# A change to a kernel

A Trainium2 kernel in raw Bass. Each change is traced through the code before it is run; then its result is given, and at the end why.

## The inputs

From the reference program:

~~~python
kernel_name = 'mk_conv_preact_d2_conv_nchw512_r4_0d3fc5'
~~~

The reference program's inputs, by name, type and shape:

~~~text
x: float32 [16, 128, 16, 16]
L0_conv_g_norm: float32 [128]
L0_conv_q_w1: float32 [128, 128]
L0_conv_q_dw: float32 [128, 1, 3, 3]
L0_conv_k_w1: float32 [128, 128]
L0_conv_k_dw: float32 [128, 1, 3, 3]
L0_conv_v_w1: float32 [128, 128]
L0_conv_v_dw: float32 [128, 1, 3, 3]
L0_conv_out_w: float32 [128, 128]
L0_conv_g_out: float32 [128]
L1_conv_w_qkv: float32 [384, 128]
L1_conv_w_dw: float32 [384, 1, 5, 5]
L1_conv_w_pw: float32 [384, 8, 1, 1]
L1_conv_w_proj: float32 [128, 256]
L1_conv_bn_gamma: float32 [128]
L1_conv_bn_beta: float32 [128]
L1_conv_bn_mean: float32 [128]
L1_conv_bn_var: float32 [128]
~~~

## The kernel

This version passes the check below. Parts that the changes do not touch are left out, as marked.

~~~python
from contextlib import ExitStack
import concourse.bass as bass
from concourse import mybir
F32 = mybir.dt.float32
F32R = mybir.dt.float32r
I32 = mybir.dt.int32
ALU = mybir.AluOpType
ACT = mybir.ActivationFunctionType
AX = mybir.AxisListType
P = 128
C = 128
B, HH, WW = 16, 16, 16
NPOS = HH * WW
PAIRS = B // 2
PC = 2 * NPOS
XL, XH = 4, 4
CG = 8
NG = 3 * C // CG
GT = C // CG
NQ = 4
QC = C // NQ
NS = NG // 2
TS = GT // 2
HC = C // 2
UC = NS * CG
US = 256
CHUNK = 8
NC = NS // CHUNK
XQ = 4
QN = B * HH // XQ
GR = (0, 0), (0, 1), (1, 0), (1, 1)
VARIANT = 1, 0, 0, 2
HD0 = 16
HD1 = 8
NH1 = C // HD1
K0, K1 = 3, 5
PITCH = 8
PAD = 16
# ... lines 39 to 42 left out
ROW_QUAD = 0, 1, 3, 2
GN1 = ((0, 2, 8), (2, 5, 10), (5, 8, 13))
KV_AT = 320
TSLOTS = 4
EPS = 1e-5
ATT_EPS = 1e-15
RSQRT_MAGIC = 1595932665.0
N0, N1 = -0.703952253, 0.703952253 * 2.38924456
H0, H1, H2 = 0.375, -1.25, 1.875
def conv_blocks_kernel(nc, x, g_norm, q_w1, q_dw, k_w1, k_dw, v_w1, v_dw, out_w, g_out,
                       w_qkv, w_dw, w_pw, w_proj, bn_gamma, bn_beta, bn_mean, bn_var, out):
    ctx = ExitStack()
    with ctx:
        def sb(name, shape, dt=F32):
            return ctx.enter_context(nc.sbuf_tensor(name, shape, dt))
        def sem(name):
            return ctx.enter_context(nc.semaphore(name))
# ... lines 60 to 68 left out
        zrow0 = cpos0[0:CG, 0:n0]
        zrow1 = xres[0:CG].rearrange("p i n -> p (i n)")[:, 0:n1]
        dwst1 = cpos0[0:CG, n0:n0 + NG * K1 * K1]
        dwst0 = cpos0[0:CG, n0 + NG * K1 * K1:n0 + NG * (K1 * K1 + K0 * K0)]
# ... lines 73 to 77 left out
        wpt = sb("wpt", [P, 2, C])
        w1q = sb("w1q", [P, C])
        pw = sb("pw", [P, NS, CG])
        ident = sb("ident", [P, P])
        mean4 = sb("mean4", [P, P])
# ... lines 83 to 87 left out
        vecs = sb("vecs", [P, 6])
        bn_inv = sb("bn_inv", [P, 1])
        bn_bias = sb("bn_bias", [P, 1])
        gstats = sb("gstats", [P, B, 6])
        gmv = sb("gmv", [P, B, 2])
        gtmp = sb("gtmp", [P, 3, B])
        newt = sb("newt", [P, 3, B])
        gn_s = sb("gn_s", [P, B])
# ... lines 96 to 110 left out
        staging = rings[:, 3:5].rearrange("p r s n -> p (r s n)")
        wst = [staging[:, n * C:(n + 1) * C] for n in range(10)]
        wproj = staging[:, 7 * C:9 * C]
        pwrep = staging[:, 10 * C:13 * C].rearrange("p (t x c) -> p t x c", t=3, x=WW)
        pwst = staging[:, 13 * C:13 * C + 3 * CG].rearrange("p (t c) -> p t c", t=3)
        with nc.sbuf_tensor("cin", [P, NC, XH, XQ, CHUNK, QN], F32) as cin:
# ... lines 117 to 122 left out
        banks = ctx.enter_context(nc.psum_tensor("bank", [P, 8, 512], F32))
        bank = [banks[:, n, :] for n in range(8)]
        gn_sums = bank[0], bank[4], bank[7]
        s_x = [sem(f"x_quarter{n}_loaded") for n in range(4)]
# ... lines 127 to 133 stand in the diff
        s_r1 = sem("tap_rows1_in_dram")
        s_t0 = sem("taps0_shifted")
        s_t1 = sem("taps1_shifted")
        s_pool = sem("pool_chain")
        s_ident = sem("identity_ready")
        s_const = sem("block_masks_ready")
        s_mask = sem("small_masks_ready")
        s_bnw = sem("bn_folded")
        s_wt = sem("weights_transposed")
        s_wte = sem("weights_out_of_psum")
# ... lines 144 to 149 stand in the diff
        s_xg0 = sem("a_first_xg_second_image_ready")
        s_xgt = sem("a_xg_transposed")
# ... lines 152 to 156 left out
        s_qkv = sem("qkv_unit_done")
        s_cin = sem("conv_in_unit_ready")
# ... lines 159 to 164 stand in the diff
        s_qm = sem("a_q_max_ready")
        s_qs = sem("a_q_shifted")
# ... lines 167 to 185 left out
        s_q1 = sem("b_q_ready")
# ... lines 187 to 204 left out
        def tile(t, xl):
            return t[:, xl * P:(xl + 1) * P]
# ... lines 207 to 216 left out
        def quad(n):
            return slice(QC * n, QC * (n + 1))
# ... lines 219 to 222 left out
        def half(n):
            return slice(HC * n, HC * (n + 1))
# ... lines 225 to 237 left out
        def odd_quads(queue, g, r, to, q, done):
            frm = to - 1 if r == 0 else (to + 1) % XH
            queue.dma_start(cin[quad(2 * g + r), :, to, q], cin[quad(2 * g + 1 - r), :, frm, q]).then_inc(done, 16)
# ... lines 241 to 251 stand in the diff
            sp.dma_start(rows1, zrow1).then_inc(s_r1, 16)
            def spread(rows, ks, done):
                size = NS * ks * PITCH
                for g in range(2):
                    for r in range(2):
                        for l in range(XL):
                            o = PAD + g * size + ks // 2 - 2 - l + 4 * (1 - r)
                            at = QC * (2 * g + r) + CG * l
                            sp.dma_start(taps[at:at + CG, 0:size], rows[:, o:o + size]).then_inc(done, 16)
            def odd_quads_of_block(b):
                for q in range(XQ - 1):
                    sp.wait_ge(s_cin, 2 * PAIRS * b + 4 * (q + 1))
                    for to in (1, 3):
# ... lines 265 to 271 stand in the diff
                        both_odd_quads(sp, g, r, c)
            sp.wait_ge(s_r0, 16)
            spread(rows0, K0, s_t0)
            odd_quads_of_block(0)
            sp.wait_ge(s_r1, 16)
            sp.wait_ge(s_tn, NS)
            spread(rows1, K1, s_t1)
            odd_quads_of_block(1)
            for i in range(PAIRS):
                for b in range(2):
                    sp.wait_ge(s_y, 2 * i + b + 1)
                    sp.dma_start(out[2 * i + b].rearrange("c h w -> c (h w)"),
                                 ring_b[:, i % 2, b * NPOS:(b + 1) * NPOS]).then_inc(s_out[i % 2], 16)
            for n in range(2):
                sp.wait_ge(s_out[n], 16 * PAIRS)
        @block.gpsimd
        def _(pool):
            g = nc.gpsimd
            links = [0]
            def link(ins):
                links[0] += 1
                ins.then_inc(s_pool, 1)
                pool.wait_ge(s_pool, links[0])
            g.memset(mean4[:, :], 1.0 / 4)
            link(g.memset(ident[:, :], 0.0))
            g.affine_select(out=ident[:, :], in_=ident[:, :], compare_op=ALU.not_equal, fill=1.0,
                            base=0, pattern=[[-1, P]], channel_multiplier=1).then_inc(s_ident, 1)
            def block_diagonal(m, w):
                mw = m[:, :].rearrange("p (n w) -> p n w", w=w)
                link(g.affine_select(out=mw, in_=mw, compare_op=ALU.is_ge, fill=0.0, base=0,
                                     pattern=[[-w, P // w], [0, w]], channel_multiplier=1))
# ... lines 303 to 314 stand in the diff
                pool.wait_ge(s_lmv, n + 1)
                if n >= 1:
                    pool.wait_ge(s_ln, n)
                link(g.tensor_scalar(y.bitcast(I32), w.bitcast(I32), -0.5, RSQRT_MAGIC, ALU.mult, ALU.add))
                link(g.tensor_tensor(out=t, in0=y, in1=y, op=ALU.mult))
# ... lines 320 to 330 left out
                g.tensor_tensor(out=ln_b[:, n % 2, :], in0=less, in1=scale, op=ALU.mult).then_inc(s_ln, 1)
            for i in range(PAIRS):
                layernorm(i)
            def band(n, ks, weight):
                if n >= TSLOTS:
                    pool.wait_ge(s_grp, n - TSLOTS + 1)
                src = taps[:, 0:NS * ks * PITCH].rearrange("p (s k n) -> p s k n", s=NS, k=ks)[:, n % NS]
                dst = tband[:, n % TSLOTS, 0:ks * 3 * QC].rearrange("p (k v z) -> p k v z", k=ks, v=3)[:, :, 0]
                g.tensor_tensor(out=dst.rearrange("p k (x o) -> p k x o", o=CG),
                                in0=src[:, :, 0:XL].unsqueeze(3).broadcast_to([P, ks, XL, CG]),
                                in1=weight.unsqueeze(1).unsqueeze(1).broadcast_to([P, ks, XL, CG]),
                                op=ALU.mult).then_inc(s_tn, 1)
# ... lines 343 to 346 left out
            def q_shift(n):
                pool.wait_ge(s_qm, n + 1)
                g.tensor_tensor(out=heads_q(n), in0=heads_q(n), in1=over_heads(qmax, n),
                                op=ALU.subtract).then_inc(s_qs, 1)
            def q_scale(n):
                pool.wait_ge(s_qr, n + 1)
                g.tensor_tensor(out=heads_q(n), in0=heads_q(n), in1=over_heads(qsum, n),
                                op=ALU.mult).then_inc(s_qn, 1)
# ... lines 355 to 360 stand in the diff
                    q_shift(m // 2)
                m = n - 16
# ... lines 363 to 378 left out
            for i in range(PAIRS):
# ... lines 380 to 382 left out
                if i == 2:
                    pool.wait_ge(s_t1, 16 * WW)
                    pool.wait_ge(s_wte, 2)
# ... lines 386 to 394 left out
        def _(act):
            a = nc.scalar
            for n, w in enumerate((q_w1, k_w1, v_w1, out_w)):
                act.dma_start(wst[n], w).then_inc(s_w0, 16)
            act.dma_start(vecs[:, 0:1], g_norm.rearrange("(c a) -> c a", a=1)).then_inc(s_w0, 16)
            for t, w in enumerate((q_dw, k_dw, v_dw)):
                n = GT * K0 * K0
                act.dma_start(dwst0[:, t * n:(t + 1) * n].rearrange("c (g k) -> c g k", g=GT),
# ... lines 403 to 414 stand in the diff
            act.wait_ge(s_w0, 16 * 5)
            a.activation(w0t[:, :], bank[0][:, 0:3 * C], ACT.Copy, scale=vecs[:, 0:1])
            a.mul(owt[:, :], bank[0][:, 3 * C:4 * C], 0.5).then_inc(s_wte, 1)
            def normed(n, src, dst):
# ... lines 419 to 435 left out
            def xn(i):
# ... lines 437 to 439 left out
                a.copy(ring_c[:, i % 2, :], bank[2][:, :]).then_inc(s_xn, 1)
            act.wait_ge(s_gn, 1)
            xg(0)
            for step in range(PAIRS + 2):
                if step + 1 < PAIRS:
                    if step + 1 == PAIRS // 2:
                        act.wait_ge(s_gn, 2)
                    xg(step + 1)
                if 0 <= step - 2 < PAIRS:
# ... lines 449 to 456 stand in the diff
                act.wait_ge(s_tn, n + 1)
                dst = tband[:, n % TSLOTS, 0:ks * 3 * QC].rearrange("p (k v z) -> p k v z", k=ks, v=3)
                for e in range(2):
                    last = a.activation(dst[:, :, 1 + e], dst[:, :, 0], ACT.Copy, scale=row_edge[:, e:e + 1])
                last.then_inc(s_tb, 1)
# ... lines 462 to 477 stand in the diff
                                  natural(xin[:, (2 * i + b) * NPOS:(2 * i + b + 1) * NPOS]))
                last.then_inc(s_xp, 1)
            act.wait_ge(s_r1, 16)
            for n in range(NS):
                if n >= TSLOTS:
# ... lines 483 to 498 left out
            def q_out(i):
                if i >= 2:
                    act.wait_ge(s_o, i - 1)
                a.copy(ring_b[:, i % 2, :], bank[1][:, :]).then_inc(s_qc, 1)
            def k_out(i):
# ... lines 504 to 506 left out
                a.copy(ring_c[:, i % 2, :], bank[2][:, :]).then_inc(s_kp, 1)
            def tanh(i):
                act.wait_ge(s_o, i + 1)
                if i >= 2:
# ... lines 511 to 516 stand in the diff
            def xg1(i):
                act.wait_ge(s_gn, 3 + [i < i1 for i0, i1, _ in GN1].index(True))
# ... lines 519 to 526 left out
            def front1(i):
                act.wait_ge(s_cx, PAIRS) if i < 2 else act.wait_ge(s_kv, i - 1)
                act.wait_ge(s_o, PAIRS) if i < 2 else act.wait_ge(s_v1, i - 1)
                for n in range(2):
                    act.wait_ge(s_cin, 2 * (PAIRS + i) + n + 1)
                    at = slice(n * PC // 2, (n + 1) * PC // 2)
                    ps = unit(n)
                    a.activation(ring_c[:, i % 2, at].rearrange("p (l c) -> p l c", l=XL),
                                 ps[:, :, HC:2 * HC], ACT.Relu)
                    a.copy(ring_b[:, i % 2, at].rearrange("p (l c) -> p l c", l=XL),
                           ps[:, :, 2 * HC:3 * HC]).then_inc(s_vr, 1)
            def raw_q_out(i):
                act.wait_ge(s_qp, i + 1)
                act.wait_ge(s_pr, PAIRS) if i < 2 else act.wait_ge(s_num, i - 1)
                a.activation(ring_d[:, i % 2, :].rearrange("p (b n y) -> p b n y", b=2, y=HH),
                             bank[4][:, :].rearrange("p (n y b) -> p b n y", b=2, y=HH), ACT.Relu).then_inc(s_q1, 1)
            def q_out1(n):
                act.wait_ge(s_qt1, n + 1)
                act.wait_ge(s_num, PAIRS + n - 1)
                to = ring_d[:, n % 2, :].rearrange("p (b l h y) -> p b l h y", b=2, l=XL, h=XH)
                frm = bank[3][:, :].rearrange("p (l h y b) -> p b l h y", l=XL, h=XH, b=2)
# ... lines 548 to 551 left out
            def half_out(i):
                act.wait_ge(s_ot, i + 1)
                a.copy(half0[:, i, :], bank[7][:, :]).then_inc(s_half, 1)
            for step in range(FRONT1 + PAIRS + 4):
# ... lines 556 to 570 left out
                if 0 <= n < PAIRS:
# ... lines 572 to 578 stand in the diff
                    for k in range(2):
                        edges(NS + TSLOTS + k, K1)
            def k_relu(i):
                if i == 0:
                    act.wait_ge(s_ce, NS + 2 * TS)
# ... lines 584 to 595 left out
            def half1_out(i):
# ... lines 597 to 599 left out
                a.copy(half1[:, i % 2, :], bank[7][:, :]).then_inc(s_half, 1)
# ... lines 601 to 607 left out
        def _(dve):
            v = nc.vector
            links = [0]
            def link(ins, meanwhile=None):
                links[0] += 1
                n = links[0]
                ins.then_inc(s_chain, 1)
# ... lines 615 to 623 stand in the diff
                link(v.scalar_tensor_tensor(out=y, in0=t, scalar=N1 / N0, in1=y, op0=ALU.add, op1=ALU.mult), work)
                link(v.tensor_tensor(t, y, y, ALU.mult), work)
                link(v.scalar_tensor_tensor(out=t, in0=t, scalar=N0 * N0, in1=w, op0=ALU.mult, op1=ALU.mult), work)
# ... lines 627 to 648 stand in the diff
                                     op=ALU.add, axis=AX.XY))
                for e in range(2):
                    last = v.tensor_reduce(row_edge[:, e:e + 1],
                                           ident[:, :].rearrange("p (g m) -> p g m", g=2)[:, :, 48 * e:48 * e + 16],
                                           op=ALU.add, axis=AX.XY)
                link(last)
# ... lines 655 to 687 stand in the diff
                if xl == 0:
# ... lines 689 to 691 left out
                return v.bn_stats(lstats[:, xl, :], tile(src, xl))
            def moments(n, src, work, begun=0):
# ... lines 694 to 702 left out
                v.tensor_scalar(lnw[:, n % 2, 1, :], lmv[:, :, 0], -1.0, None, ALU.mult).then_inc(s_lmv, 1)
            def conv_in(n, i, ps):
                o = i % 2 * QN // 2
                v.transpose(cin[:, :, 2 * n, i // 2, :, o:o + QN // 2],
                            ps[:, :, 0:UC].rearrange("p l (s c) -> p s l c", c=CG)).then_inc(s_cin, 1)
            def x_stats(b0, b1):
                for b in range(b0, b1):
                    if b % 4 == 0:
# ... lines 711 to 724 stand in the diff
                    def convert(n, i=step - 3):
                        dve.wait_ge(s_qkv, 2 * i + n + 1)
                        conv_in(n, i, unit(2 + n))
                    work = [lambda n=n: convert(n) for n in range(2)]
                if step < PAIRS:
# ... lines 730 to 745 stand in the diff
                    g = 2 * (n % TS) + q
                    to, frm = cpos[n % NS // TS], bank[set_banks(n) + q]
                    if paired(n):
                        for x in range(2):
                            last = v.transpose(to[half(x), :, :, g * CG:(g + 1) * CG],
# ... lines 751 to 761 left out
            def k_max(i):
                dve.wait_ge(s_kq, i + 1)
                v.tensor_reduce(kneg[:, 2 * i:2 * i + 2],
                                bank[0][:, :].rearrange("p (n y b) -> p b n y", b=2, y=HH),
# ... lines 766 to 773 stand in the diff
                if m >= 0 and m % 2 == 0 and m // 2 < NQ:
# ... lines 775 to 788 left out
            def silu(i):
                dve.wait_ge(s_th, i + 1)
                v.scalar_tensor_tensor(out=ring_d[:, i % 2, :], in0=ring_d[:, i % 2, :], scalar=1.0,
                                       in1=bank[4][:, :], op0=ALU.add, op1=ALU.mult).then_inc(s_sl, 1)
            def x1(i):
                dve.wait_ge(s_zt, i + 1)
                dve.wait_ge(s_xp, i + 1)
                v.scalar_tensor_tensor(out=xres[:, i, :], in0=bank[7][:, :], scalar=vecs[:, 1:2],
                                       in1=xres[:, i, :], op0=ALU.mult, op1=ALU.add).then_inc(s_x1, 1)
# ... lines 798 to 805 left out
            def kv_mask(n):
# ... lines 807 to 812 left out
                v.tensor_tensor(ctxm[:, n % 2, :, C:C + NH1],
                                mask8[:, :].rearrange("p (h d) -> p h d", d=HD1)[:, :, 0].unsqueeze(1).broadcast_to([P, 2, NH1]),
                                kv[:, :, QC:QC + 1].broadcast_to([P, 2, NH1]), ALU.mult).then_inc(s_kvm, 1)
# ... lines 816 to 830 left out
            for step in range(FRONT1 + PAIRS + 1):
                work = []
                n = step - FRONT1
                if 0 <= step - 6 < PAIRS:
                    work.append(lambda: x1(step - 6))
                begun = 0
                for c, (i0, i1, at) in enumerate(GN1[:2]):
                    if step == at + 1 + (c == 0):
                        if 0 <= step - 4 < PAIRS:
# ... lines 840 to 846 stand in the diff
                    left()
                if 0 <= step - 3 < PAIRS:
# ... lines 849 to 854 stand in the diff
                    k_max(step)
                for c, (i0, i1, at) in enumerate(GN1[:2]):
                    if step == at:
                        gn_variance(2 + c, 2 * i0, 2 * (i1 - i0), gn_sums[c])
# ... lines 859 to 867 left out
                i0, i1, at = GN1[2]
# ... lines 869 to 877 stand in the diff
            dve.wait_ge(s_kv, PAIRS - 1)
            for b in range(2):
                last = v.tensor_scalar(ring_v[:, 0, b, :, 0:QC], blocks(cpos[2][:, 0].rearrange("p x c -> p (x c)")),
                                       mask_b[:, b:b + 1], None, ALU.mult)
            last.then_inc(s_vfirst, 1)
            def y(i):
# ... lines 884 to 886 left out
                for b in range(2):
                    v.tensor_tensor(natural(ring_b[:, i % 2, b * NPOS:(b + 1) * NPOS]),
                                    bank[2][:, b * NPOS:(b + 1) * NPOS].rearrange("p (l h y) -> p l h y", l=XL, h=XH),
                                    image3(xres[:, i, :], b), ALU.add).then_inc(s_y, 1)
# ... lines 891 to 899 left out
        def _(pe):
            t_ = nc.tensor
            def transposes(dst, src):
                for xl in range(XL):
                    last = t_.transpose(tile(dst, xl), src(xl), ident[:, :])
                return last
            def product(dst, stationary, moving, start=True, stop=True):
# ... lines 907 to 913 stand in the diff
                        for r in range(2):
                            x = (XL * (2 * n + r) - 2 + l) % WW
                            at = x % XL * P + x // XL * QC
                            o = l % 2 * US
                            last = product(bank[n0 + 2 * n + l // 2][quad(2 * g + r), o:o + UC], rows[:, at:at + QC],
# ... lines 919 to 923 left out
            pe.wait_ge(s_ident, 1)
# ... lines 925 to 927 left out
            last.then_inc(s_wt, 1)
            pe.wait_ge(s_wte, 1)
# ... lines 930 to 934 left out
            def front_units(i):
                pe.wait_ge(s_xn, i + 1)
                for n in range(2):
# ... lines 938 to 944 stand in the diff
                    i = step
# ... lines 946 to 962 left out
            pe.wait_ge(s_bnw, 1)
            pe.wait_ge(s_w, 16 * 8)
            pe.wait_ge(s_cin, 2 * PAIRS)
# ... lines 966 to 974 stand in the diff
                order = [ks // 2] + [k for k in range(ks) if k != ks // 2]
# ... lines 976 to 978 left out
                elif s >= 4:
# ... lines 980 to 987 stand in the diff
                    for j in (0, 2, 1, 3):
                        o = (3 * k + VARIANT[j]) * QC
                        for g in range(2):
                            at = quad(j if n < NS else ROW_QUAD[j])
                            dst = bank[set_banks(n) + g][at, 0:B * HH].rearrange("p (q i n) -> p q i n", q=XQ, i=2)
                            src = cin[half(g), s // CHUNK, j, :, s % CHUNK].rearrange("p q (i n) -> p q i n", i=2)
# ... lines 994 to 997 left out
            def conv_two_sets(m):
# ... lines 999 to 1002 left out
                if m == 0:
# ... lines 1004 to 1010 stand in the diff
                    for variant, x0, x1 in ((0, 1, 3), (1, 0, 1), (2, 3, 4)):
                        at = (3 * k + variant) * QC
                        for h in range(2):
                            s = 2 * m + h
                            for g in range(2):
                                o = B * HH * (variant == 2)
                                dst = bank[set_banks(NS + 2 * m) + g][quad(2 * h + (variant == 0)), o:o + (x1 - x0) * B * HH]
                                src = cin[half(g), c, x0:x1, :, s % CHUNK].rearrange("p x q (i n) -> p (x q) i n", i=2)
# ... lines 1019 to 1033 left out
            for n in range(NS):
                if n == 2:
                    pe.wait_ge(s_wte, 2)
# ... lines 1037 to 1055 left out
            def attend(i):
# ... lines 1057 to 1059 left out
                    pe.wait_ge(s_sl, i)
                for b in range(2):
# ... lines 1062 to 1067 stand in the diff
                for xl in range(XL):
                    last = product(tile(bank[5 + i % 2], xl), tile(ring_d[:, i % 2, :], xl), owt[:, :])
# ... lines 1070 to 1075 left out
            def qkv1(i):
# ... lines 1077 to 1082 left out
                for n in range(2):
                    if i >= 1:
# ... lines 1085 to 1091 stand in the diff
                    pe.wait_ge(s_ce, 2 * NS - 4)
                else:
                    pe.wait_ge(s_qc1, i)
                transposes(bank[3], lambda xl: cpos[0][:, i, xl]).then_inc(s_qt1, 1)
            def kv_product(n):
# ... lines 1097 to 1112 left out
                for x in range(2 * XL if n < PAIRS else XL):
                    for q in range(NQ):
                        if n < PAIRS:
                            rows, cols = half(q // 2), slice(x * HC + q % 2 * QC, x * HC + q % 2 * QC + QC)
# ... lines 1117 to 1119 left out
                        to = kv_sums(n).rearrange("p b c -> p (b c)")[quad(q)]
# ... lines 1121 to 1123 left out
            def attend1(n):
                pe.wait_ge(s_kvm, n + 1)
                pe.wait_ge(s_q1, n + 1) if n < PAIRS else pe.wait_ge(s_qc1, n - PAIRS + 1)
# ... lines 1127 to 1130 left out
                for b in range(2):
                    for j in range(2):
                        last = product(bank[5 + b][:, j * (C + NH1):(j + 1) * (C + NH1)],
                                       tile(ring_d[:, n % 2, :], 2 * b + j), ctxm[:, n % 2, b, :])
                last.then_inc(s_num, 1)
# ... lines 1136 to 1142 stand in the diff
            def gn_of_block1(c, k):
                i0, i1, _ = GN1[c]
# ... lines 1145 to 1147 left out
            for step in range(FRONT1 + PAIRS + 2):
# ... lines 1149 to 1160 left out
                    context(step - 2)
                if 0 <= step - 1 < PAIRS:
# ... lines 1163 to 1168 stand in the diff
                    gn_of_block1(0, 1)
                if 0 <= n < PAIRS:
# ... lines 1171 to 1191 left out
            pe.wait_ge(s_q1, PAIRS)
# ... lines 1193 to 1241 left out
~~~

## The check

Each version is built for the chip and then run in the instruction-level simulator with its race detector on. The run must end, and the outputs must be finite and agree with the reference within bounds. A version can fail by a data race, a semaphore race, a deadlock, NaN or inf, wrong values, a read of memory that it has not written, or a refusal by the build. The simulator fills memory that was never written with NaN and refuses most reads of bytes that still belong to an earlier tile. The race detector takes semaphore waits and drains, with what follows from them, as order. Queue order serves between TensorE's matmuls and transposes, except in the row-tile case below; on another engine it does not order a compute instruction's write after an earlier compute instruction's read, whatever the distance. It also counts as data races, when nothing orders them, two engines on one PSUM bank and 32-partition quadrant, reads included; two matmuls from different row tiles of one tiling mode into one bank and quadrant; and two Pool instructions in which different Q7 cores both read or both write the same 16 partitions, the cores being counted from each operand's start partition. A wait on an engine's compute instruction covers its earlier compute instructions. Most reads of SBUF or PSUM bytes last written under another tensor's name are refused, padding included.

## Change 1, to the kernel above

~~~diff
--- before.py
+++ after.py
@@ -127,7 +127,6 @@
         s_w0 = sem("block0_weights_loaded")
         s_w = sem("other_weights_loaded")
         s_dw = sem("taps_loaded")
-        s_zero = sem("tap_rows_zeroed")
         s_z0 = sem("tap_rows0_ready")
         s_z1 = sem("tap_rows1_ready")
         s_r0 = sem("tap_rows0_in_dram")
@@ -144,6 +143,7 @@
         s_chain = sem("dve_chain")
         s_gnv = sem("gn_operand_ready")
         s_gnp = sem("gn_product_done")
+        s_gnr = sem("gn_sums_out_of_psum")
         s_gn = sem("gn_ready")
         s_xp = sem("residual_ready")
         s_xg = sem("a_xg_ready")
@@ -159,6 +159,7 @@
         s_tn = sem("inner_band_ready")
         s_tb = sem("band_ready")
         s_da = sem("odd_quads_of_first_quarters")
+        s_odd = sem("last_odd_quads_copied_by_engines")
         s_db = [sem(f"last_odd_quads_of_chunk{n}") for n in range(NC)]
         s_grp = sem("conv_sets_done")
         s_ce = sem("conv_banks_free")
@@ -241,11 +242,21 @@
         def both_odd_quads(queue, g, r, c):
             to, frm = (cin[quad(2 * g + n), c, :, XQ - 1] for n in (r, 1 - r))
             queue.dma_start(to[:, 1:4:2], frm[:, 2::-2] if r else frm[:, 0:3:2]).then_inc(s_db[c], 16)
+        def copied_odd_quads(i, to, g, r):
+            frm = to - 1 if r == 0 else (to + 1) % XH
+            o = i % 2 * QN // 2
+            return (cin[quad(2 * g + n), 0, t, XQ - 1, :, o:o + QN // 2] for n, t in ((r, to), (1 - r, frm)))
         @block.sync
         def _(sp):
             for n in range(4):
                 sp.dma_start(xin[:, n * 1024:(n + 1) * 1024].rearrange("p (b n) -> p b n", b=4),
                              x[4 * n:4 * n + 4].rearrange("b c h w -> c b (h w)")).then_inc(s_x[n], 16)
+            sp.dma_start(staging[:, 4 * C:7 * C].rearrange("p (t c) -> p t c", t=3),
+                          w_qkv.rearrange("(t p) c -> p t c", t=3)).then_inc(s_w, 16)
+            sp.dma_start(wproj, w_proj).then_inc(s_w, 16)
+            sp.dma_start(pwst, w_pw.rearrange("(t p) c h w -> p t (c h w)", t=3)).then_inc(s_w, 16)
+            for n, vec in enumerate((g_out, bn_gamma, bn_beta, bn_mean, bn_var)):
+                sp.dma_start(vecs[:, n + 1:n + 2], vec.rearrange("(c a) -> c a", a=1)).then_inc(s_w, 16)
             sp.wait_ge(s_z0, 1)
             sp.dma_start(rows0, zrow0).then_inc(s_r0, 16)
             sp.wait_ge(s_z1, 1)
@@ -265,7 +276,7 @@
                         for g, r in GR:
                             odd_quads(sp, g, r, to, q, s_da)
                 sp.wait_ge(s_cin, 2 * PAIRS * (b + 1))
-                for r in range(2):
+                for r in range(2 * b):
                     both_odd_quads(sp, 0, r, 0)
                 for c in range(1, NC):
                     for g, r in GR:
@@ -303,12 +314,27 @@
                 return g.affine_select(out=mw, in_=mw, compare_op=ALU.is_ge, fill=0.0, base=w - 1,
                                        pattern=[[w, P // w], [0, w]], channel_multiplier=-1)
             block_diagonal(mean4, 4).then_inc(s_const, 1)
-            g.memset(zrow0, 0.0).then_inc(s_zero, 1)
-            g.memset(zrow1, 0.0).then_inc(s_zero, 1)
+            g.memset(zrow0, 0.0)
+            link(g.memset(zrow1, 0.0))
             g.memset(mask16[:, :], float(HD0) ** -0.5)
             link(g.memset(mask8[:, :], 1.0))
             block_diagonal(mask16, HD0)
             block_diagonal(mask8, HD1).then_inc(s_const, 1)
+            def tap_rows():
+                pool.wait_ge(s_dw, 16 * 4)
+                rows = zrow0[:, PAD:PAD + NG * K0 * PITCH].rearrange("c (g s k n) -> c g s k n", g=2, s=NS, k=K0)
+                src = dwst0.rearrange("c (s g k n) -> c g s k n", s=NS, g=2, k=K0)
+                for h in range(2):
+                    last = g.tensor_copy(rows[:, h, :, :, 0:K0], src[:, h, :, :, ::-1])
+                last.then_inc(s_z0, 1)
+                rows = zrow1[:, PAD:PAD + NG * K1 * PITCH].rearrange("c (g t s k n) -> c g t s k n", g=2, t=3, s=TS,
+                                                                    k=K1)
+                src = dwst1.rearrange("c (s g t k n) -> c g t s k n", s=TS, g=2, t=3, k=K1)
+                for h in range(2):
+                    for t in range(3):
+                        last = g.tensor_copy(rows[:, h, t, :, :, 0:K1], src[:, h, t, :, :, ::-1])
+                last.then_inc(s_z1, 1)
+            tap_rows()
             def layernorm(n):
                 y, t = lnt[:, 0, :], lnt[:, 1, :]
                 scale, w, less = ln_s[:, n % 2, :], lnw[:, n % 2, 0, :], lnw[:, n % 2, 1, :]
@@ -355,6 +381,16 @@
             pool.wait_ge(s_t0, 16 * WW)
             pool.wait_ge(s_mask, 1)
             for n in range(NS):
+                if n == TSLOTS:
+                    pool.wait_ge(s_cin, 2 * (PAIRS - 1))
+                    for to in (1, 3):
+                        for h, r in GR:
+                            to_quad, from_quad = copied_odd_quads(PAIRS - 2, to, h, r)
+                            g.tensor_copy(to_quad, from_quad).then_inc(s_odd, 1)
+                    pool.wait_ge(s_cin, 2 * PAIRS)
+                    for r in range(2):
+                        to_quad, from_quad = copied_odd_quads(PAIRS - 1, 3, 1, r)
+                        g.tensor_copy(to_quad, from_quad).then_inc(s_odd, 1)
                 band0(n)
                 m = n - 2 - TSLOTS
                 if m >= 0 and m % 2 == 0 and m // 2 < NQ:
@@ -403,12 +439,6 @@
                               w.rearrange("(g c) a h w -> c g (a h w)", c=CG)).then_inc(s_dw, 16)
             act.dma_start(dwst1.rearrange("c (g k) -> c g k", g=NG),
                           w_dw.rearrange("(g c) a h w -> c g (a h w)", c=CG)).then_inc(s_dw, 16)
-            act.dma_start(staging[:, 4 * C:7 * C].rearrange("p (t c) -> p t c", t=3),
-                          w_qkv.rearrange("(t p) c -> p t c", t=3)).then_inc(s_w, 16)
-            act.dma_start(wproj, w_proj).then_inc(s_w, 16)
-            act.dma_start(pwst, w_pw.rearrange("(t p) c h w -> p t (c h w)", t=3)).then_inc(s_w, 16)
-            for n, vec in enumerate((g_out, bn_gamma, bn_beta, bn_mean, bn_var)):
-                act.dma_start(vecs[:, n + 1:n + 2], vec.rearrange("(c a) -> c a", a=1)).then_inc(s_w, 16)
             act.wait_ge(s_ident, 1)
             a.activation(kneg[:, 0:1], ident[:, 0:1], ACT.Exp)
             act.wait_ge(s_wt, 1)
@@ -449,8 +479,8 @@
                     xn(step - 2)
                 if 0 <= step - 1 < PAIRS:
                     front_normed(step - 1)
-            def last_odd_quads(b):
-                act.wait_ge(s_cin, 2 * PAIRS * (b + 1))
+            def last_odd_quads_of_block1():
+                act.wait_ge(s_cin, 2 * PAIRS * 2)
                 for r in range(2):
                     both_odd_quads(act, 1, r, 0)
             def edges(n, ks):
@@ -462,16 +492,19 @@
             act.wait_ge(s_mask, 1)
             for n in range(TSLOTS):
                 edges(n, K0)
-            last_odd_quads(0)
+            act.wait_ge(s_cin, 2 * PAIRS)
+            for r in range(2):
+                to_quad, from_quad = copied_odd_quads(PAIRS - 1, 3, 0, r)
+                a.copy(to_quad, from_quad).then_inc(s_odd, 1)
             act.wait_ge(s_wt, 2)
             a.copy(w1t[:, :].rearrange("p (t h e) -> p h t e", t=3, e=HD1),
                    bank[4][:, 0:3 * C].rearrange("p (h t e) -> p h t e", t=3, e=HD1))
             a.copy(w1q[:, :].rearrange("p (g s e) -> p g s e", g=2, e=HD1),
                    bank[4][:, 0:3 * C].rearrange("p (s g t e) -> p g s t e", g=2, t=3, e=HD1)[:, :, :, 0])
             for g in range(2):
-                a.copy(pw[half(g), :, :].rearrange("p (t s) o -> p t s o", t=3),
-                       bank[5][half(g), 0:3 * C].rearrange("p (s g t o) -> p g t s o", s=TS, g=2, t=3)[:, g])
-            a.copy(wpt[:, :, :].rearrange("p t c -> p (t c)"), bank[6][:, 0:2 * C]).then_inc(s_wte, 1)
+                last = a.copy(pw[half(g), :, :].rearrange("p (t s) o -> p t s o", t=3),
+                                  bank[5][half(g), 0:3 * C].rearrange("p (s g t o) -> p g t s o", s=TS, g=2, t=3)[:, g])
+            last.then_inc(s_wte, 1)
             def residual(i):
                 for b in range(2):
                     last = a.copy(image3(xres[:, i, :], b),
@@ -511,6 +544,8 @@
                     act.wait_ge(s_pr, i - 1)
                 a.activation(ring_d[:, i % 2, :], bank[4][:, :], ACT.Tanh, scale=0.5).then_inc(s_th, 1)
             def z_normed(i):
+                if i == 0:
+                    act.wait_ge(s_wt, 3)
                 if i >= 2:
                     act.wait_ge(s_zt, i - 1)
                 normed(PAIRS + i, bank[5 + i % 2][:, :], ring_e[:, i % 2, :])
@@ -572,7 +607,7 @@
                     front1(n)
                     raw_q_out(n)
                 if n == PAIRS - 1:
-                    last_odd_quads(1)
+                    last_odd_quads_of_block1()
                 if 0 <= n - 4 < TSLOTS:
                     edges(NS + n - 4, K1)
                 if n == PAIRS + 1:
@@ -615,9 +650,8 @@
                 if meanwhile:
                     meanwhile.pop(0)()
                 dve.wait_ge(s_chain, n)
-            def rsqrt(dst, var, n, work=None):
+            def rsqrt(dst, n, work=None):
                 w, y, t = newt[:, 0, 0:n], newt[:, 1, 0:n], newt[:, 2, 0:n]
-                link(v.tensor_scalar(w, var, EPS, None, ALU.add), work)
                 link(v.tensor_scalar(y.bitcast(I32), w.bitcast(I32), -0.5, RSQRT_MAGIC, ALU.mult, ALU.add), work)
                 link(v.tensor_tensor(t, y, y, ALU.mult), work)
                 link(v.tensor_tensor(t, t, w, ALU.mult), work)
@@ -627,22 +661,6 @@
                 link(v.tensor_scalar(w, t, N0 * H0, N0 * H1, ALU.mult, ALU.add), work)
                 link(v.tensor_tensor(t, t, w, ALU.mult), work)
                 link(v.scalar_tensor_tensor(out=dst, in0=t, scalar=N0 * H2, in1=y, op0=ALU.add, op1=ALU.mult), work)
-            def tap_rows():
-                dve.wait_ge(s_dw, 16 * 4)
-                dve.wait_ge(s_zero, 1)
-                rows = zrow0[:, PAD:PAD + NG * K0 * PITCH].rearrange("c (g s k n) -> c g s k n", g=2, s=NS, k=K0)
-                src = dwst0.rearrange("c (s g k n) -> c g s k n", s=NS, g=2, k=K0)
-                for g in range(2):
-                    last = v.tensor_copy(rows[:, g, :, :, 0:K0], src[:, g, :, :, ::-1])
-                last.then_inc(s_z0, 1)
-                dve.wait_ge(s_zero, 2)
-                rows = zrow1[:, PAD:PAD + NG * K1 * PITCH].rearrange("c (g t s k n) -> c g t s k n", g=2, t=3, s=TS,
-                                                                    k=K1)
-                src = dwst1.rearrange("c (s g t k n) -> c g t s k n", s=TS, g=2, t=3, k=K1)
-                for g in range(2):
-                    for t in range(3):
-                        last = v.tensor_copy(rows[:, g, t, :, :, 0:K1], src[:, g, t, :, :, ::-1])
-                last.then_inc(s_z1, 1)
             def small_masks():
                 v.tensor_reduce(mask_c[:, :], ident[:, :].rearrange("p (j o) -> p o j", o=CG), op=ALU.add, axis=AX.X)
                 link(v.tensor_reduce(mask_b[:, :], ident[:, :].rearrange("p (h y b) -> p b h y", h=XH, b=2),
@@ -655,33 +673,47 @@
                 for n in range(2):
                     v.tensor_copy(ring_v[:, n, :, :, QC], mask_b[:, :].unsqueeze(2).broadcast_to([P, 2, XL * NQ]))
                 v.tensor_scalar(row_edge[:, :], row_edge[:, :], -1.0, 1.0, ALU.mult, ALU.add).then_inc(s_mask, 1)
-            def fold_batchnorm():
+            def spread_pointwise():
                 dve.wait_ge(s_w, 16 * 8)
                 for t in range(3):
-                    v.tensor_copy(pwrep[:, t], pwst[:, t, :].unsqueeze(1).broadcast_to([P, WW, CG]))
-                rsqrt(bn_inv[:, :], vecs[:, 5:6], 1)
-                link(v.tensor_tensor(bn_bias[:, :], bn_inv[:, :], vecs[:, 2:3], ALU.mult))
-                v.tensor_scalar(wst[9].rearrange("p (g s e) -> p g s e", g=2, e=HD1),
-                                wst[7].rearrange("p (s g e) -> p g s e", g=2, e=HD1), bn_bias[:, :], None, ALU.mult)
-                v.tensor_scalar(wst[8], wst[8], bn_bias[:, :], None, ALU.mult).then_inc(s_bnw, 1)
-                link(v.tensor_tensor(bn_inv[:, :], bn_bias[:, :], vecs[:, 4:5], ALU.mult))
-                v.tensor_tensor(bn_bias[:, :], vecs[:, 3:4], bn_inv[:, :], ALU.subtract)
+                    last = v.tensor_copy(pwrep[:, t], pwst[:, t, :].unsqueeze(1).broadcast_to([P, WW, CG]))
+                last.then_inc(s_bnw, 1)
+            def fold_batchnorm():
+                w, y, t = (newt[:, n, 0:1] for n in range(3))
+                yield link(v.tensor_scalar(w, vecs[:, 5:6], EPS, None, ALU.add))
+                yield link(v.tensor_scalar(y.bitcast(I32), w.bitcast(I32), -0.5, RSQRT_MAGIC, ALU.mult, ALU.add))
+                yield link(v.tensor_tensor(t, y, y, ALU.mult))
+                yield link(v.tensor_tensor(t, t, w, ALU.mult))
+                yield link(v.scalar_tensor_tensor(out=y, in0=t, scalar=N1 / N0, in1=y, op0=ALU.add, op1=ALU.mult))
+                yield link(v.tensor_tensor(t, y, y, ALU.mult))
+                yield link(v.scalar_tensor_tensor(out=t, in0=t, scalar=N0 * N0, in1=w, op0=ALU.mult, op1=ALU.mult))
+                yield link(v.tensor_scalar(w, t, N0 * H0, N0 * H1, ALU.mult, ALU.add))
+                yield link(v.tensor_tensor(t, t, w, ALU.mult))
+                yield link(v.scalar_tensor_tensor(out=bn_inv[:, :], in0=t, scalar=N0 * H2, in1=y,
+                                                  op0=ALU.add, op1=ALU.mult))
+                yield link(v.tensor_tensor(bn_bias[:, :], bn_inv[:, :], vecs[:, 2:3], ALU.mult))
+                yield v.tensor_scalar(wst[9].rearrange("p (g s e) -> p g s e", g=2, e=HD1),
+                                      wst[7].rearrange("p (s g e) -> p g s e", g=2, e=HD1), bn_bias[:, :], None, ALU.mult)
+                yield v.tensor_scalar(wst[8], wst[8], bn_bias[:, :], None, ALU.mult).then_inc(s_bnw, 1)
+                yield link(v.tensor_tensor(bn_inv[:, :], bn_bias[:, :], vecs[:, 4:5], ALU.mult))
+                yield link(v.tensor_tensor(bn_bias[:, :], vecs[:, 3:4], bn_inv[:, :], ALU.subtract))
             def gn_aggregate(c, b0, n):
                 for b in range(b0, b0 + n):
                     last = v.bn_aggr(gmv[:, b, :], gstats[:, b, :])
                 last.then_inc(s_gnv, 1)
             def gn_variance(c, b0, n, ps):
-                m, d = gtmp[:, 0, 0:n], gtmp[:, 1, 0:n]
+                d = gtmp[:, 1, 0:n]
                 dve.wait_ge(s_gnp, 2 * c + 1)
                 dve.wait_ge(s_gnv, 2 * c + 1)
-                link(v.tensor_copy(m, ps[:, 0:n]))
-                link(v.tensor_tensor(d, gmv[:, b0:b0 + n, 0], m, ALU.subtract))
-                link(v.tensor_tensor(d, d, d, ALU.mult))
-                v.tensor_tensor(gmv[:, b0:b0 + n, 1], gmv[:, b0:b0 + n, 1], d, ALU.add).then_inc(s_gnv, 1)
-            def gn_scale(c, b0, n, ps, work=None):
+                link(v.tensor_tensor(d, gmv[:, b0:b0 + n, 0], ps[:, 0:n], ALU.subtract))
+                v.tensor_tensor(d, d, d, ALU.mult).then_inc(s_gnv, 1)
+                v.tensor_copy(gtmp[:, 0, 0:n], ps[:, 0:n])
+            def gn_read(c, n, ps):
                 dve.wait_ge(s_gnp, 2 * c + 2)
-                link(v.tensor_copy(gtmp[:, 2, 0:n], ps[:, B:B + n]))
-                rsqrt(gn_s[:, b0:b0 + n], gtmp[:, 2, 0:n], n, work)
+                v.tensor_scalar(newt[:, 0, 0:n], ps[:, B:B + n], EPS, None, ALU.add).then_inc(s_gnr, 1)
+            def gn_scale(c, b0, n, work=None):
+                dve.wait_ge(s_gnr, c + 1)
+                rsqrt(gn_s[:, b0:b0 + n], n, work)
                 v.scalar_tensor_tensor(out=gn_b[:, b0:b0 + n], in0=gtmp[:, 0, 0:n], scalar=-1.0,
                                        in1=gn_s[:, b0:b0 + n], op0=ALU.mult, op1=ALU.mult).then_inc(s_gn, 1)
             def tile_stats(n, src, xl):
@@ -711,14 +743,17 @@
                         dve.wait_ge(s_x[b // 4], 16)
                     last = v.bn_stats(gstats[:, b, :], xin[:, b * NPOS:(b + 1) * NPOS])
                 return last
+            dve.wait_ge(s_ident, 1)
+            small_masks()
             link(x_stats(0, B // 2))
             gn_aggregate(0, 0, B // 2)
             gn_variance(0, 0, B // 2, bank[7])
-            gn_scale(0, 0, B // 2, bank[7])
+            gn_read(0, B // 2, bank[7])
+            gn_scale(0, 0, B // 2)
             dve.wait_ge(s_gn, 1)
             v.tensor_scalar(image3(ring_a[:, 0, :], 1), natural(xin[:, NPOS:2 * NPOS]), gn_s[:, 1:2], gn_b[:, 1:2],
                             ALU.mult, ALU.add).then_inc(s_xg0, 1)
-            tap_rows()
+            x_stats(B // 2, B - 2)
             for step in range(PAIRS + 3):
                 work = []
                 if 0 <= step - 3 < PAIRS:
@@ -730,16 +765,19 @@
                     moments(step, bank[X_BANKS[step % 3]][:, :], None)
                 for left in work:
                     left()
-                if step == 0:
-                    link(x_stats(B // 2, B))
+                if step == 1:
+                    link(x_stats(B - 2, B))
                     gn_aggregate(1, B // 2, B // 2)
-                if step == 1:
+                if step == 2:
                     gn_variance(1, B // 2, B // 2, bank[7])
-                if step == 2:
-                    gn_scale(1, B // 2, B // 2, bank[7])
-                    dve.wait_ge(s_ident, 1)
-                    small_masks()
-                    fold_batchnorm()
+                    gn_read(1, B // 2, bank[7])
+                    gn_scale(1, B // 2, B // 2)
+                if step == PAIRS + 1:
+                    spread_pointwise()
+            dve.wait_ge(s_cin, 2 * PAIRS)
+            for h, r in GR:
+                to_quad, from_quad = copied_odd_quads(PAIRS - 1, 1, h, r)
+                v.tensor_copy(to_quad, from_quad).then_inc(s_odd, 1)
             def conv_out(n):
                 dve.wait_ge(s_grp, n + 1)
                 for q in range(2):
@@ -766,8 +804,11 @@
                                 op=ALU.max, axis=AX.XY, negate=True).then_inc(s_kn, 1)
             dve.wait_ge(s_r0, 16)
             dve.wait_ge(s_r1, 16)
+            fold = fold_batchnorm()
             for n in range(NS):
                 conv_out(n)
+                if n >= NS - 16:
+                    next(fold, None)
                 if n % 2 == 1 and n // 2 < NQ:
                     q_max(n // 2)
                 m = n - 9
@@ -840,7 +881,8 @@
                             begun = XL - 1
                             work[0:0] = [lambda xl=xl: tile_stats(PAIRS + step - 4, bank[5 + step % 2][:, :], xl)
                                          for xl in range(begun)]
-                        gn_scale(2 + c, 2 * i0, 2 * (i1 - i0), gn_sums[c], work)
+                        gn_read(2 + c, 2 * (i1 - i0), gn_sums[c])
+                        gn_scale(2 + c, 2 * i0, 2 * (i1 - i0), work)
                 if 0 <= step - 4 < PAIRS:
                     moments(PAIRS + step - 4, bank[5 + step % 2][:, :], work, begun)
                 for left in work:
@@ -849,6 +891,9 @@
                     silu(step - 3)
                 if 0 <= step - 2 < PAIRS:
                     ctx_mask(step - 2)
+                if step == 2:
+                    dve.wait_ge(s_wt, 3)
+                    v.tensor_copy(wpt[:, :, :].rearrange("p t c -> p (t c)"), bank[6][:, 0:2 * C]).then_inc(s_wte, 1)
                 if 0 <= step - 6 < PAIRS:
                     x1_stats(step - 6)
                 if 1 <= step < PAIRS:
@@ -869,9 +914,11 @@
                 if step == at:
                     gn_variance(4, 2 * i0, 2 * (i1 - i0), gn_sums[2])
                 if step == at + 1:
-                    gn_scale(4, 2 * i0, 2 * (i1 - i0), gn_sums[2])
+                    gn_read(4, 2 * (i1 - i0), gn_sums[2])
                 if 0 <= n - 1 < PAIRS:
                     attn_div(n - 1)
+                if step == at + 1:
+                    gn_scale(4, 2 * i0, 2 * (i1 - i0))
             for n in range(NS, 2 * NS):
                 conv_out(n)
             dve.wait_ge(s_ce, 2 * NS)
@@ -907,7 +954,11 @@
                 return t_.matmul(dst, stationary, moving, start=start, stop=stop, skip_group_check=True)
             def gn_mean(c, k, b0, n, ps):
                 pe.wait_ge(s_gnv, 2 * c + k + 1)
-                product(ps[:, B * k:B * k + n], mean4[:, :], gmv[:, b0:b0 + n, k]).then_inc(s_gnp, 1)
+                if k == 0:
+                    product(ps[:, 0:n], mean4[:, :], gmv[:, b0:b0 + n, 0]).then_inc(s_gnp, 1)
+                    product(ps[:, B:B + n], mean4[:, :], gmv[:, b0:b0 + n, 1], stop=False)
+                else:
+                    product(ps[:, B:B + n], mean4[:, :], gtmp[:, 1, 0:n], start=False).then_inc(s_gnp, 1)
             def units(n, rows, w, n0):
                 for l in range(XL):
                     for g in range(2):
@@ -938,7 +989,7 @@
                     if i >= 1:
                         pe.wait_ge(s_cin, 2 * (i - 1) + n + 1)
                     if i == 0 and n == 1:
-                        pe.wait_ge(s_gn, 2)
+                        pe.wait_ge(s_gnr, 2)
                     units(n, ring_c[:, i % 2, :], w0t, 4).then_inc(s_qkv, 1)
             for step in range(PAIRS + 3):
                 if step < PAIRS:
@@ -966,9 +1017,7 @@
             for n in range(3):
                 t_.transpose(tile(bank[4], n), wst[4 + n], ident[:, :])
             for n in range(3):
-                product(tile(bank[5], n), pwrep[:, n].rearrange("p x c -> p (x c)"), ident[:, :])
-            for n in range(2):
-                last = t_.transpose(tile(bank[6], n), wst[9 - n], ident[:, :])
+                last = product(tile(bank[5], n), pwrep[:, n].rearrange("p x c -> p (x c)"), ident[:, :])
             last.then_inc(s_wt, 1)
             def conv(n, ks):
                 s, band = n % NS, tband[:, n % TSLOTS, :]
@@ -980,8 +1029,9 @@
                     pe.wait_ge(s_ce, n - 3)
                 if n == 0:
                     pe.wait_ge(s_da, (XQ - 1) * 16 * 8)
-                if s % CHUNK == 0:
-                    pe.wait_ge(s_db[s // CHUNK], (n // NS + 1) * 16 * 4)
+                    pe.wait_ge(s_odd, 2 * 8)
+                if n in (CHUNK, 2 * CHUNK):
+                    pe.wait_ge(s_db[n // CHUNK], 16 * 4)
                 for k in order:
                     dy = k - ks // 2
                     lo, hi = max(0, -dy), min(HH, HH - dy)
@@ -1004,7 +1054,7 @@
                     pe.wait_ge(s_da, 2 * (XQ - 1) * 16 * 8)
                 c = 2 * m // CHUNK
                 if 2 * m % CHUNK == 0:
-                    pe.wait_ge(s_db[c], 2 * 16 * 4)
+                    pe.wait_ge(s_db[c], (2 if c else 1) * 16 * 4)
                 for k in order:
                     dy = k - K1 // 2
                     lo, hi = max(0, -dy), min(HH, HH - dy)
@@ -1062,6 +1112,8 @@
                     last = product(image(bank[4][:, :], b), ctxm[:, i % 2, b, 0:C], image(ring_b[:, i % 2, :], b))
                 last.then_inc(s_o, 1)
             def project(i):
+                if i == 0:
+                    pe.wait_ge(s_wte, 3)
                 pe.wait_ge(s_sl, i + 1)
                 if i >= 2:
                     pe.wait_ge(s_nrm, PAIRS + i - 1)
@@ -1085,7 +1137,7 @@
                         pe.wait_ge(s_vr, 2 * i - 1 + n)
                     units(n, ring_a[:, i % 2, :], w1t, 0).then_inc(s_qkv, 1)
             def raw_q(i):
-                pe.wait_ge(s_q1, i) if i else pe.wait_ge(s_gn, 4)
+                pe.wait_ge(s_q1, i) if i else pe.wait_ge(s_gnr, 4)
                 product(bank[4][:, :], w1q[:, :], ring_a[:, i % 2, :]).then_inc(s_qp, 1)
             def q_transpose1(i):
                 if i == 0:
@@ -1136,7 +1188,7 @@
             def o_transpose(n):
                 pe.wait_ge(s_div, n + 1)
                 if n == 0:
-                    pe.wait_ge(s_gn, 5)
+                    pe.wait_ge(s_gnr, 5)
                 else:
                     pe.wait_ge(s_half, n)
                 transposes(bank[7], lambda xl: tile(ring_e[:, n % 2, :], xl)).then_inc(s_ot, 1)
@@ -1163,6 +1215,11 @@
                     k_back(step - 1)
                 if 1 <= step < PAIRS:
                     kq_transpose(step)
+                if step == 1:
+                    pe.wait_ge(s_bnw, 2)
+                    for n in range(2):
+                        last = t_.transpose(tile(bank[6], n), wst[9 - n], ident[:, :])
+                    last.then_inc(s_wt, 1)
                 if step == GN1[0][2]:
                     gn_of_block1(0, 0)
                 if step == GN1[0][2] + 1:
~~~

### Trace

1. Hunks in order.
- `s_zero` goes; `s_gnr` and `s_odd` are new.
- `copied_odd_quads` yields half-quarter slices of `cin`, chunk 0, quarter 3.
- SP takes the eight `s_w` loads from ACT; for b=0 SP drops its chunk 0 odd quads.
- Pool takes `tap_rows` from DVE, and ten `tensor_copy` of `cin` before `band0(4)`.
- ACT loses the `s_w` loads, gains two odd-quad copies, no longer writes `wpt`, and `z_normed(0)` waits `s_wt` 3.
- DVE: `rsqrt` loses its EPS link, batchnorm folding becomes a generator, `gn_variance` is reordered, `gn_read` is new, the block 0 statistics move, there are four odd-quad copies, and the `wpt` copy from bank 6 is added.
- PE: `gn_mean` becomes three matmuls accumulating in `ps[:, B:B+n]`; `s_gn` waits turn to `s_gnr`; `s_db` waits change; the bank 6 transposes move to step 1; `project(0)` waits `s_wte` 3.

2. Count of `s_odd`. Pool: `for to in (1, 3)` by four of `GR` is 8, plus `for r in range(2)` is 2, making 10. ACT gives 2, DVE 4. The total is 16, and PE's `pe.wait_ge(s_odd, 2 * 8)` asks for 16. Since that is every increment, no subset can meet it. Coverage: pair 6 has to=1,3 in all four quads (Pool); pair 7 has to=3 by Pool (g=1) and ACT (g=0), and to=1 by DVE (all four). That is complete for chunk 0.

3. Are the sources written? For r=0 `frm = to - 1` is 0 or 2; for r=1 `(to + 1) % XH` is 2 or 0. `conv_in` writes `cin[:, :, 2 * n, i // 2, :, o:...]`, so tiles 0 and 2, quarter 3, with o=0 for pair 6 and 16·4/2=32 for pair 7. `s_cin` 14 covers pair 6 and 16 covers pair 7. The reads are ordered.

4. `s_db`. Chunk 0 now gets only block 1's copies: SP g=0 gives 2, ACT g=1 gives 2, so 64, matching `(2 if c else 1) * 16 * 4` with c=0. Chunks 1 and 2 get 64 per block. In block 0, n=8 and n=16 wait for 64. In block 1 only `conv_two_sets` waits. Whether `conv` itself still runs with n>=24 (it has `ROW_QUAD` for that) lies in left-out lines; this stays undecided.

5. `tap_rows` on Pool. `g.memset(zrow0, 0.0)` is followed by `link(g.memset(zrow1, 0.0))`, whose wait covers the earlier memset. The four tap loads are awaited with `s_dw` 64. Each block of copies ends in its increment, and SP's waits on `s_z0` and `s_z1` cover the earlier copies. Nothing is lost with `s_zero`.

6. `s_w` on SP: three loads plus five vectors are 8, so 128, the value that `spread_pointwise` awaits. `s_bnw` goes to 1 there and to 2 after `wst[8]` in the fold. The fold yields 15 times, and `n >= NS - 16` gives 16 calls for NS=24, so it is exhausted before the block 1 transposes.

7. `gn_mean` with k=0, c=0. PE issues
`product(ps[:, 0:n], ...).then_inc(s_gnp, 1)` and then
`product(ps[:, B:B + n], mean4[:, :], gmv[:, b0:b0 + n, 1], stop=False)` with no increment.
DVE in `gn_variance(0, 0, 8, bank[7])` waits `s_gnp` 1 and `s_gnv` 1, then runs `v.tensor_tensor(d, gmv[...], ps[:, 0:n], ALU.subtract)`. Is the second matmul ordered against that read? The wait for 1 covers the first matmul and what came before it, not the one after it. `s_gnv` 1 is DVE's own increment. So PE may be writing columns 16 to 23 of bank 7 while DVE reads columns 0 to 7 of bank 7, in all four quadrants. The Trainium skill's PSUM page says that a TensorE write and a VectorE read on one bank and quadrant collide, also at disjoint columns. This pair is unordered.

8. The other side of the same function. DVE runs
`v.tensor_tensor(d, d, d, ALU.mult).then_inc(s_gnv, 1)` and only then
`v.tensor_copy(gtmp[:, 0, 0:n], ps[:, 0:n])`.
PE for k=1 waits `s_gnv` at 2·0+1+1=2, which the multiply raises, and issues `product(ps[:, B:B + n], mean4[:, :], gtmp[:, 1, 0:n], start=False)` into bank 7. Does anything make it wait for the copy? The increment sits on the instruction in front of the copy, so the copy is not covered, and no other wait stands in `gn_mean`. The copy reads bank 7 beside PE's write: a second unordered pair. It recurs for c=1 and for `gn_sums` in block 1.

9. Values of that chain: the first two matmuls both start with `start=True`; the second clears the bank's bits but not the data in columns 0 to 7. The third adds onto columns 16 and up, where the bits are set. The sum is mean of variance plus mean of d squared, which is what was formed before. Values are sound; only the order fails.

10. Pool copies beside the bands. `band0(3)` works over P partitions, so core 2 writes partitions 32 to 47. The copy to `quad(1)` starts at partition 32, so core 0, counted from its start, writes 32 to 47. Between them stands `pool.wait_ge(s_cin, 2 * (PAIRS - 1))`; `s_cin` is raised by DVE, and no printed DVE line of that phase waits on `s_tn`. The Trainium skill's GPSIMD page says consecutive Pool instructions are no barrier between cores. This looks like another race of the same class. Afterwards `band(4)` waits `s_grp` 1, which follows conv(0) and so `s_odd` 16; that side is closed.

11. Bank 6 and `wpt`. PE's transposes raise `s_wt` to 3, DVE waits for 3 at step 2, copies, and raises `s_wte` to 3; `project(0)` waits for 3 and `z_normed(0)` for `s_wt` 3. PE issues the transposes at step 1, before `project(0)`, so no cycle shows among the printed lines. `s_gnr` counts 1 to 5 in step with c, and waits 2, 4 and 5 fit.

12. Weighing: the pairs of steps 7 and 8 lack order on every schedule, and occur in the very first group norm, before convolutions, before the Pool copies of step 10 and before anything undecided in step 4. No deadlock, count error or illegal operand turned up ahead of them. The forecast is a data race reported on bank 7 between PE's `gn_mean` matmuls and DVE's reads in `gn_variance`.

Verdict before the run: it fails with a data race (chance of passing: 4 in 100).

### Result

The version failed with a data race.

~~~text
PsumBankConflict: PSUM bank conflict (core 0): DVE READ(bank) and the earlier PE WRITE(bank) both use PSUM bank 7, partitions 0-31, and nothing orders them: the earlier instruction is PE instruction #2 and engine DVE is only synchronized with PE instructions through #1.
Prior Instruction I-2644 :  PE Matmult out=[dt.float32@bank_set+3600:[[4096, 128], [1, 8]]] in=[dt.float32@gmv_set+1:[[32, 128], [2, 8]], dt.float32@mean4_set:[[128, 128], [1, 128]]] start_tensor_calc=True stop_tensor_calc=False tile_size=(128, 128) tile_position=(0, 0) 
Current Instruction I-1544 : DVE TensorTensor wait:S[gn_operand_ready]>=1 out=[dt.float32@gtmp_set+16:[[48, 128], [1, 8]]] in=[dt.float32@gmv_set:[[32, 128], [2, 8]], dt.float32@bank_set+3584:[[4096, 128], [1, 8]]] op=AluOpType.subtract  update:S[dve_chain]++1
~~~

## Trying a fix

Step 7 found it: the PE write is the `stop=False` product at bank 7 columns 16 to 23 (PE #2), the DVE read is `gn_variance`'s subtract, and `s_gnp` reaches only PE #1. Steps 8 and 10 name the two further gaps, mended here too.

~~~diff
--- before.py
+++ after.py
@@ -383,4 +383,5 @@
             for n in range(NS):
                 if n == TSLOTS:
+                    pool.wait_ge(s_tn, TSLOTS)
                     pool.wait_ge(s_cin, 2 * (PAIRS - 1))
                     for to in (1, 3):
@@ -707,6 +708,6 @@
                 dve.wait_ge(s_gnv, 2 * c + 1)
                 link(v.tensor_tensor(d, gmv[:, b0:b0 + n, 0], ps[:, 0:n], ALU.subtract))
+                v.tensor_copy(gtmp[:, 0, 0:n], ps[:, 0:n])
                 v.tensor_tensor(d, d, d, ALU.mult).then_inc(s_gnv, 1)
-                v.tensor_copy(gtmp[:, 0, 0:n], ps[:, 0:n])
             def gn_read(c, n, ps):
                 dve.wait_ge(s_gnp, 2 * c + 2)
@@ -956,6 +957,6 @@
                 pe.wait_ge(s_gnv, 2 * c + k + 1)
                 if k == 0:
-                    product(ps[:, 0:n], mean4[:, :], gmv[:, b0:b0 + n, 0]).then_inc(s_gnp, 1)
-                    product(ps[:, B:B + n], mean4[:, :], gmv[:, b0:b0 + n, 1], stop=False)
+                    product(ps[:, 0:n], mean4[:, :], gmv[:, b0:b0 + n, 0])
+                    product(ps[:, B:B + n], mean4[:, :], gmv[:, b0:b0 + n, 1], stop=False).then_inc(s_gnp, 1)
                 else:
                     product(ps[:, B:B + n], mean4[:, :], gtmp[:, 1, 0:n], start=False).then_inc(s_gnp, 1)
~~~

`s_gnp` now covers both opening products, and `s_gnv` covers the copy, so each bank 7 access waits for the other engine; counts stay the same. `s_tn` at 4 orders `band0(0)` to `band0(3)` before Pool's shifted copies and needs nothing later, so no cycle arises. The remaining risk is a hidden fault in left-out lines: where the second group norm's products stand in PE's steps, and whether bank 6 is free at step 1. Chance of passing: 77 in 100.

The patched version deadlocked.

~~~text
DeadlockException: Deadlock detected!
simulate(): machine quiescent with 18 timeline(s) still parked — deadlock:
  core 0 I-1083: parked on SemWait { wait: SyncWait { sync_type: semaphore, id: 154, ant_name: Some("a_k_back_transposed"), wait_mode: sem_ge_imm, wait_value: Some(2), wait_reg: None }, receive_overhead_ns: 8 }
  core 0 I-1085: parked on DeviceAcquire { device: Engine { engine: Activation, component: WAIT_STAGE }, role: OTHER, parts: DeviceParts { mask: 65535, mode: 0 } }
  core 0 I-140: parked on SemWait { wait: SyncWait { sync_type: semaphore, id: 135, ant_name: Some("conv_in_unit_ready"), wait_mode: sem_ge_imm, wait_value: Some(20), wait_reg: None }, receive_overhead_ns: 0 }
  core 0 I-1912: parked on SemWait { wait: SyncWait { sync_type: semaphore, id: 157, ant_name: Some("a_ctx_done"), wait_mode: sem_ge_imm, wait_value: Some(1), wait_reg: None }, receive_overhead_ns: 7 }
[cut]
~~~

### A second try, on top of the first

The bank 7 message is gone; a second fault that it hid now shows. ACT waits for `a_k_back_transposed` 2, `k_back(1)`, and DVE for `a_ctx_done` 1, `context(0)`: both belong to PE's step 2. SP's `conv_in_unit_ready` 20 is 16+4, block 1's first quarter. The PE line lies in the cut part. At step 1 the change runs `for n in range(2)` in the loop body. It leaves `n` at 1, and the following `if 0 <= n < PAIRS:` then holds, where `n` is likely `step - FRONT1`, negative at that step. PE thus likely enters block 1's work for pair 1 and waits for operands that need its own later steps. The repair must leave `n` alone, so the loop variable is renamed. The other added loops in step bodies bind no `n`.

~~~diff
--- before.py
+++ after.py
@@ -1219,6 +1219,6 @@
                 if step == 1:
                     pe.wait_ge(s_bnw, 2)
-                    for n in range(2):
-                        last = t_.transpose(tile(bank[6], n), wst[9 - n], ident[:, :])
+                    for j in range(2):
+                        last = t_.transpose(tile(bank[6], j), wst[9 - j], ident[:, :])
                     last.then_inc(s_wt, 1)
                 if step == GN1[0][2]:
~~~

With `n` untouched, step 1 skips block 1's branch and PE goes on to `context(0)` and `k_back(1)`, which ACT and DVE await. The two transposes and `s_wt` 3 stay as they were. What remains is unseen so far: bank 6 at step 1 must be free of the last `conv_out`, which `k_back(0)` likely covers, and the later group norms of block 1 run for the first time. Chance of passing: 83 in 100.

The patched version passed the check.

The pass confirms both cures: the bank 7 order, and the rename that ended the deadlock. The rename changes nothing but the rebinding of `n`. That `n` is `step - FRONT1` and what PE ran at step 1 are inferred, since those lines are left out; bank 6's freedom at step 1 rests on left-out lines too. The first try placed the remaining risk in left-out lines, but the loop that rebinds `n` was printed in the change. No run tested the moved copy or the `s_tn` wait alone. DVE's subtract now awaits both opening products.

## Why change 1 failed

The rule comes from the first message and from the Trainium skill's PSUM page: a TensorE write and a VectorE read in one bank and quadrant need order, even at disjoint columns. Before the change, k=0 issued one matmul, which carried the increment, and the next matmul waited for an `s_gnv` increment placed after the linked copy.

The second fault is one of Python scope: a `for` loop rebinds its variable in the enclosing function, so later tests in the same step see the loop's last value. Before the change, the bank 6 loop stood ahead of the step loop, where this did no harm.

A chip is exposed to the bank 7 fault too: on overlap it raises `PSUM_COLLISION`, and a colliding read mostly gets wrong data. The chip itself was not run.

The trace in hindsight. The forecast was right, and step 7 decided it. Step 1 is false: "three matmuls accumulating in `ps[:, B:B+n]`"; two target that range and one targets `ps[:, 0:n]`, as step 9 has it. Step 8's pair is real by the code but was not reported; the patched version orders it. Step 10's Pool pair was not reported either; the patched version keeps the copies and orders them with the `s_tn` wait. Step 11 followed the semaphores but overlooked that the moved `for n in range(2)` rebinds `n`; the first try's deadlock and the passing rename show it. What step 4 left undecided rests on left-out lines; the pass shows no failure there.

To carry over. When a matmul is added after one that carries the semaphore increment, check that the wait of a reader on another engine covers the last write before it to that PSUM bank and quadrant, and that the next matmul's wait covers every such read before it, whatever the columns. When a loop is moved into another loop's body, check that its variable is not one that the body still reads.
